# A change to a kernel

A Trainium2 kernel in Tile for eight cores. Each change is traced through the code before it is run; then its result is given, and at the end why.

## The inputs

From the reference program:

~~~python
kernel_name = 'mk_perceiver_d1_seqx_r4_2cb2ee'
~~~

The reference program's inputs, by name, type and shape, before any split over the cores:

~~~text
x: bfloat16 [16, 64, 1024]
ctx_4096: bfloat16 [16, 1024, 1024]
L0_xattn_Wq: bfloat16 [1024, 1024]
L0_xattn_Wk: bfloat16 [1024, 256]
L0_xattn_Wv: bfloat16 [1024, 256]
L0_xattn_Wo: bfloat16 [1024, 1024]
L0_attn_wq: bfloat16 [1024, 1024]
L0_attn_bq: bfloat16 [1024]
L0_attn_wk: bfloat16 [1024, 256]
L0_attn_bk: bfloat16 [256]
L0_attn_wv: bfloat16 [1024, 256]
L0_attn_bv: bfloat16 [256]
L0_ffn_w_gate: bfloat16 [2752, 1024]
L0_ffn_w_up: bfloat16 [2752, 1024]
L0_ffn_w_down: bfloat16 [1024, 2752]
L0_ffn_s_gate: bfloat16 [1]
L0_ffn_s_up: bfloat16 [1]
L0_ffn_s_down: bfloat16 [1]
~~~

## The kernel

This version passes the check below. Parts that the changes do not touch are left out, as marked.

~~~python
import math
import numpy as np
from concourse import bass, mybir
from concourse.masks import make_identity
from concourse.kernels.custom_comms.mesh import tile_mesh_allgather_device
BF = mybir.dt.bfloat16
HF = mybir.dt.float16
F32 = mybir.dt.float32
U16 = mybir.dt.uint16
ALU = mybir.AluOpType
ACT = mybir.ActivationFunctionType
AX = mybir.AxisListType
# ... lines 13 to 15 left out
SM_SCALE = 32 ** -0.5
# ... lines 17 to 27 left out
def _tables():
# ... lines 29 to 36 left out
    return np.concatenate([rot, np.cos(ang)[:, d].T, np.sin(ang)[:, d].T], axis=1).astype(np.float32)
def kernel(tc, ins, outs):
    nc = tc.nc
    pe, dve, act, pool = nc.tensor, nc.vector, nc.scalar, nc.gpsimd
    ctx = ins["ctx_4096"]
    tab_d = nc.inline_tensor(_tables())
    act.preload_act_table_set("natural_log_exp_and_others")
    cm = tc.sbuf_pool(name="const", bufs=1)
    cst = cm.__enter__()
    cm2 = tc.sbuf_pool(name="shared", bufs=1)
    sb = cm2.__enter__()
    cm3 = tc.psum_pool(name="ps", bufs=1)
    ps = cm3.__enter__()
    at = {}
    top = [0]
    def place(key, nbytes):
        at[key] = top[0]
        top[0] += (nbytes + 31) // 32 * 32
    for key, nbytes in (
        ("xs", 2048), ("xlnqn", 2048), ("lnT", 2048), ("brow", 3072), ("tabf", 1024), ("isc", 2048), ("t1", 4096), ("t2", 4096), ("pk", 2 * NPK),
        ("KT0", 2048), ("KT1", 2048), ("V0", 2112), ("V1", 2112), ("cn1", 8192), ("cn2", 8192), ("cT0", 8192),
        ("cn0", 8192), ("cT1", 8192), ("wk", 4096), ("wv", 4096),
        ("KT2", 2048), ("KT3", 2048), ("V2", 2112), ("V3", 2112), ("qT", 2048), ("pT", 8192), ("swk", 4096), ("swv", 4096),
    ):
# ... lines 61 to 67 stand in the diff
    def sh(key, shape, dt, name=None, bufs=1):
        return sb.tile(shape, dt, name=name or key, tag=name or key, bufs=bufs, offset=at[key])
    def kv(tag="kv"):
        return ps.tile([128, 512], F32, name="p" + tag, tag=tag, bufs=2)
    def kvb(dt=BF, tag="kv"):
        return ps.tile([128, 1024], dt, name="pb" + tag, tag=tag, bufs=2)
    ident = cst.tile([128, 128], BF, name="ident")
    make_identity(nc, ident[:])
    eps = cst.tile([128, 1], F32, name="eps")
    dve.memset(eps[:], EPS)
    xs = sh("xs", [128, 1024], BF)
    wk = sh("wk", [128, 8, 256], BF)
    wv = sh("wv", [128, 8, 256], BF)
    cn = []
    def load_ctx(ch, n=1):
        t = sh(f"cn{ch % 3}", [128, 4, 1024], BF, f"ctx{ch}")
        cn.append(t)
        b, h = divmod(ch, 2)
        src = ctx[b, h * 512:(h + 1) * 512, :].rearrange("(a p) d -> p a d", p=128)
        for i in range(0, 4, 4 // n):
            if ch == 0 and i == 1:
                nc.sync.dma_start(out=xs[:], in_=ins["x"].rearrange("b q d -> (b q) d"))
            nc.sync.dma_start(out=t[:, i:i + 4 // n], in_=src[:, i:i + 4 // n])
    def big(name):
        return cst.tile([128, 2, 4, 1024], BF, name=name, tag="wbig", bufs=3)
    def load_perm(t, w):
        for c in range(2):
            for r in range(4):
                nc.sync.dma_start(out=t[:, c, r], in_=w.rearrange("(c jj r d) n -> c r jj d n", c=2, jj=4, r=4)[c, r])
    load_ctx(0, 4)
    nc.sync.dma_start(out=wk[:], in_=ins["L0_xattn_Wk"].rearrange("(a p) n -> p a n", p=128))
    nc.sync.dma_start(out=wv[:], in_=ins["L0_xattn_Wv"].rearrange("(a p) n -> p a n", p=128))
    wq = cst.tile([128, 8, 1024], BF, name="wq", tag="wbig", bufs=3)
    nc.sync.dma_start(out=wq[:], in_=ins["L0_xattn_Wq"].rearrange("(a p) n -> p a n", p=128))
    load_ctx(1)
    wn = []
    wnat = cst.tile([128, 2 * 3072 + NI], BF, name="wnat", tag="wnpk")
    for nm in ("L0_ffn_w_gate", "L0_ffn_w_up"):
# ... lines 106 to 108 left out
        nc.sync.dma_start(out=t[:, 0:2], in_=ins[nm][0:256].rearrange("(a p) d -> p a d", p=128))
        nc.sync.dma_start(out=t[0:88, 2], in_=ins[nm][256:344])
        wn.append(t)
    wdn = wnat[:, 6144:6144 + NI]
    nc.sync.dma_start(out=wdn, in_=ins["L0_ffn_w_down"][:, :])
    load_ctx(2)
    load_ctx(3)
    wraw0 = big("wraw0")
    load_perm(wraw0, ins["L0_xattn_Wo"])
    swk = sh("swk", [128, 2, 4, 256], BF)
    load_perm(swk, ins["L0_attn_wk"])
    swv = sh("swv", [128, 2, 4, 256], BF)
    load_perm(swv, ins["L0_attn_wv"])
    tabf = sh("tabf", [128, 256], F32)
    nc.sync.dma_start(out=tabf[:], in_=tab_d[:])
    brow = sh("brow", [1, 1536], BF)
    bq_src = ins["L0_attn_bq"].rearrange("(o c jj r d) -> o c jj r d", o=1, c=2, jj=4, r=4)
    for c in range(2):
        for r in range(4):
            m = c * 4 + r
            pool.dma_start(out=brow[:, m * 128:(m + 1) * 128].rearrange("p (jj d) -> p jj d", jj=4), in_=bq_src[:, c, :, r])
    pool.dma_start(out=brow[:, 1024:1280], in_=ins["L0_attn_bk"].rearrange("(o n) -> o n", o=1))
    pool.dma_start(out=brow[:, 1280:1536], in_=ins["L0_attn_bv"].rearrange("(o n) -> o n", o=1))
    sc3 = cst.tile([128, 3], BF, name="sc3")
    for i, nm in enumerate(("L0_ffn_s_gate", "L0_ffn_s_up", "L0_ffn_s_down")):
        pool.dma_start(out=sc3[:, i:i + 1], in_=ins[nm].rearrange("(o n) -> o n", o=1).to_broadcast([128, 1]))
    def permute(dst, src):
        dv = dst.rearrange("p k (c r jj d) -> p (k c) r jj d", c=2, r=4, jj=4)
        sv = src.rearrange("p k (c jj r d) -> p (k c) jj r d", c=2, jj=4, r=4)
        for r in range(4):
            dve.tensor_copy(dv[:, :, r], sv[:, :, :, r])
    identh = cst.tile([128, 128], HF, name="identh")
    dve.tensor_copy(identh[:], ident[:])
    identf = cst.tile([128, 128], F32, name="identf")
    dve.tensor_copy(identf[:], ident[:])
    onesf = cst.tile([128, 128], F32, name="onesf")
    dve.memset(onesf[:], 1.0)
    avg = cst.tile([128, 128], BF, name="avg")
    dve.memset(avg[:], 1.0 / 1024)
    ones = cst.tile([128, 128], BF, name="ones")
    dve.memset(ones[:], 1.0)
    isc = sh("isc", [128, 8, 128], BF)
    for j in range(8):
        dve.tensor_scalar(isc[:, j], ident[:], float(4 ** j), None, op0=ALU.mult)
    xT = cst.tile([128, 8, 128], BF, name="xT")
# ... lines 154 to 174 stand in the diff
        permute(xp[:].rearrange("p (o n) -> p o n", o=1), xs[:].rearrange("p (o n) -> p o n", o=1))
        for m in range(8):
            pe.transpose(p[:, m * 128:(m + 1) * 128], xp[:, m * 128:(m + 1) * 128], ident[:])
        dve.tensor_copy(xT[:], p[:].rearrange("p (a b) -> p a b", a=8))
        dve.tensor_copy(rotm[:], tabf[:, 0:128])
        dve.tensor_copy(cs[:], tabf[:, 128:256].rearrange("p (a b) -> p a b", a=2))
    bcol = cst.tile([128, 10], F32, name="bcol")
    bvb = cst.tile([128, 128], F32, name="bvb")
    def spread_biases():
        p = kv()
        for m in range(10):
            pe.matmul(p[:, m:m + 1], lhsT=brow[:, m * 128:(m + 1) * 128], rhs=ones[0:1, 0:1], start=True, stop=True)
        dve.tensor_copy(bcol[:], p[:, 0:10])
        p = kv()
        for c in range(2):
# ... lines 190 to 197 stand in the diff
                pe.matmul(p[:], lhsT=lnT[:, k], rhs=wq[:, k, c * 512:(c + 1) * 512], start=k == 0, stop=k == 7)
            dve.tensor_copy(qn[:, c].rearrange("p r jj d -> p jj r d"), p[:].rearrange("p (jj r d) -> p jj r d", jj=4, r=4))
        p = kvb(HF)
        for m in range(8):
            pe.transpose(p[:, m * 128:(m + 1) * 128], qn[:, m // 4, m % 4].rearrange("p jj d -> p (jj d)"), identh[:])
        for c in range(2):
            dve.tensor_copy(qT[:, c].rearrange("p b r q -> p r b q"), p[:, c * 512:(c + 1) * 512].rearrange("p (r b q) -> p r b q", r=4, b=2))
    KT = [sh(f"KT{i}", [128, 2, 512], HF) for i in range(4)]
    V = [sh(f"V{i}", [128, 4, 8, 33], HF) for i in range(4)]
    for i in range(4):
        pool.memset(V[i][:, :, :, 32:33], 1.0)
    done = set()
    def wait(*keys):
        while not done.issuperset(keys):
            yield None
    def kv_chunk(ch):
        cT = sh(f"cT{ch % 2}", [128, 8, 512], BF, f"cT_{ch}")
        for a in range(4):
            p = kvb()
            for k in range(8):
                pe.transpose(p[:, k * 128:(k + 1) * 128], cn[ch][:, a, k * 128:(k + 1) * 128], ident[:])
            dve.tensor_copy(cT[:, :, a * 128:(a + 1) * 128], p[:].rearrange("p (a b) -> p a b", a=8))
            yield 0.55, 0.1
        for c in range(2):
            p = kv()
            for k in range(8):
                pe.matmul(p[:], lhsT=wk[:, k, c * 128:(c + 1) * 128], rhs=cT[:, k], start=k == 0, stop=k == 7)
            act.copy(KT[ch][:, c], p[:])
            yield 2.1, 0
        for g in range(2):
            p = kv()
# ... lines 229 to 233 left out
        done.add(f"kv{ch}")
    def attn(acc, b, h):
        ch = b * 2 + h
        for c in range(2):
            for g in range(2):
                s4 = ps.tile([128, 4, 512], F32, name="s4", tag="s4", bufs=1)
                for a in range(2):
                    for jj in range(4):
                        q0 = jj * 32
                        pe.matmul(
                            s4[:, jj, a * 256:(a + 1) * 256],
                            lhsT=KT[ch][q0:q0 + 32, c, (g * 2 + a) * 128:(g * 2 + a + 1) * 128],
                            rhs=qT[q0:q0 + 32, c, b], start=True, stop=True, tile_position=(q0, 0),
                        )
                pT = sh("pT", [128, 4, 2, 256], BF, "pT", 2)
                act.activation(pT[:].rearrange("p j a q -> p j (a q)"), s4[:], ACT.Exp, scale=SM_SCALE)
                for jj in range(4):
                    for rp in range(2):
                        for a in range(2):
                            pe.matmul(
                                acc[c][:, jj * 2 + rp], lhsT=pT[:, jj, a, rp * 128:(rp + 1) * 128],
                                rhs=V[ch][:, g * 2 + a, c * 4 + jj], start=(h == 0 and g == 0 and jj == 0 and rp == 0 and a == 0),
                                stop=(h == 1 and g == 1 and jj == 3 and rp == 1 and a == 1),
                            )
                yield 0.9, 1.7
    def new_acc():
        return [ps.tile([128, 8, 33], F32, name="acc", tag="acc", bufs=2) for _ in range(2)]
    asum = cst.tile([128, 9], F32, name="asum")
    asums = cst.tile([128, 8, 4], F32, name="asums")
    mine = cst.tile([128, 4], F32, name="mine")
    pk = sh("pk", [128, NPK], U16)
    pieces = [(i, a, wnat[:, i * 3072 + a * 1024:i * 3072 + min((a + 1) * 1024, NI if i == 2 else 3072)]) for i in range(3) for a in range(3)]
    def ffn_stats():
        dve.memset(mine[:, 3:4], 0.0)
        for i, a, src in pieces:
            if a == 1:
                dve.tensor_reduce(asum[:, i * 3 + a:i * 3 + a + 1], src, axis=AX.X, op=ALU.add, apply_absolute_value=True)
            else:
                junk = sh("t1", [128, 1024], BF, "junk", 2)
                act.activation(junk[:, 0:src.shape[1]], src, ACT.Abs, accum_out=asum[:, i * 3 + a:i * 3 + a + 1])
        dve.tensor_reduce(mine[:, 0:3], asum[:].rearrange("p (i a) -> p i a", i=3), axis=AX.X, op=ALU.add)
        tile_mesh_allgather_device(tc, asums[:], mine[:], "R P F -> S P R F", replica_groups=GROUPS)
    thr = cst.tile([128, 2, 3], F32, name="thr")
    wm = cst.tile([128, 3], F32, name="wm")
    got = {}
    def ffn_pack():
        s8 = cst.tile([128, 4], F32, name="s8")
        dve.tensor_reduce(s8[:], asums[:].rearrange("p r f -> p f r"), axis=AX.X, op=ALU.add)
        p = kv()
        pe.matmul(p[:, 0:4], lhsT=onesf[:], rhs=s8[:], start=True, stop=True)
        dve.tensor_scalar(wm[:], p[:, 0:3], 1.0 / (NI * 1024), None, op0=ALU.mult)
        dve.tensor_scalar(thr[:, 0], wm[:], EPS, 0.5, op0=ALU.add, op1=ALU.mult)
        dve.tensor_scalar(thr[:, 1], wm[:], EPS, -0.5, op0=ALU.add, op1=ALU.mult)
        yield 0.1, 0.5
        for i, a, src in pieces:
            n = src.shape[1]
            t1 = sh("t1", [128, 1024], BF, "t1", 2)
            t2 = sh("t2", [128, 1024], BF, "t2", 2)
            if i < 2:
                o1, o2, si = [t[:].rearrange(f"p (c {o}) -> p c {o2}", c=2, r=4, jj=4) for t, o, o2 in
                              ((t1, "r jj d", "jj r d"), (t2, "r jj d", "jj r d"))] + [src.rearrange("p (c jj r d) -> p c jj r d", c=2, jj=4, r=4)]
# ... lines 295 to 297 left out
            for u1, u2, w in halves:
                dve.tensor_scalar(u1, w, thr[:, 1, i:i + 1], 3.0, op0=ALU.is_lt, op1=ALU.mult)
                dve.tensor_scalar(u2, w, thr[:, 0, i:i + 1], None, op0=ALU.is_gt)
            dve.tensor_tensor(t1[:, 0:n], t1[:, 0:n], t2[:, 0:n], op=ALU.add)
            p = kv()
# ... lines 303 to 305 left out
                    pe.matmul(p[:, 0:rows], lhsT=t1[0:rows, m * 128:(m + 1) * 128], rhs=isc[0:rows, m, 0:rows], start=m == 0, stop=m == 7)
                o0 = i * 344 + a * 128
                dve.tensor_copy(pk[:, o0:o0 + rows], p[:, 0:rows])
            else:
                js = [0, 1, 2, 3, 5, 4] if a == 2 else list(range(8))
                for j in js:
                    rows = min(128, n - j * 128)
                    pe.matmul(p[0:rows, 0:128], lhsT=t1[:, j * 128:j * 128 + rows], rhs=isc[:, j], start=j == 0, stop=j == js[-1])
                dve.tensor_copy(pk[:, 688 + a * 128:688 + (a + 1) * 128], p[:, 0:128])
            yield 0.4, 0.6
# ... lines 316 to 321 stand in the diff
        return kv()
    def bc(ap, n=8):
        return ap.rearrange("p (o q) -> p o q", o=1).to_broadcast([128, n, 64])
    def mean_of(src, p):
        for m in range(8):
            pe.matmul(p, lhsT=avg[:], rhs=src[:, m], start=m == 0, stop=m == 7)
    def center(src, hold):
        xb = wt([128, 8, 64], BF, "xb", 2, "b8")
        act.copy(xb[:], src)
        yield 0, 0.7
        p = kv()
        mean_of(xb, p[:, 0:64])
        d = wt([128, 8, 64], F32, "dcen", 2)
        dve.tensor_tensor(d[:], src, bc(p[:, 0:64]), op=ALU.subtract)
        sq = wt([128, 8, 64], BF, "sq", 2, "b8")
        act.activation(sq[:], d[:], ACT.Square)
        yield 0.25, 1.5
        p = kv()
        mean_of(sq, p[:, 0:64])
        r = wt([128, 64], F32, "rstd", 2)
        act.activation(r[:], p[:, 0:64], ACT.Ln, bias=eps[:])
        act.activation(r[:], r[:], ACT.Exp, scale=-0.5)
        hold.extend((d, r))
        yield 0.25, 0.1
    x2a = cst.tile([128, 8, 2, 64], F32, name="x2a")
    xqT = cst.tile([128, 8, 2, 64], BF, name="xqT")
    beta = cst.tile([128, 2, 64], F32, name="beta")
    A = {}
# ... lines 350 to 364 stand in the diff
            for rp in range(2):
                i = c * 2 + rp
                pe.transpose(p[:, i * 128:(i + 1) * 128], A[b][:, c, rp].rearrange("p jj d -> p (jj d)"), identh[:])
        dve.tensor_copy(aT[:], p[:, 0:512].rearrange("p (m q) -> p m q", m=8))
        yield 0.25, 0.7
        wov = wo[:].rearrange("p c r n -> p (c r) n")
        p = cp()
        for m in range(8):
            for k in range(8):
                pe.matmul(p[:, m * 64:(m + 1) * 64], lhsT=wov[:, k, m * 128:(m + 1) * 128], rhs=aT[:, k], start=k == 0, stop=k == 7)
        x1T = wt([128, 8, 64], F32, "x1T")
        dve.tensor_tensor(x1T[:], p[:].rearrange("p (m q) -> p m q", m=8), xT[:, :, b * 64:(b + 1) * 64], op=ALU.add)
        yield 1.9, 0.8
        hold = []
        yield from center(x1T[:], hold)
        d, r = hold
        xn = wt([128, 8, 64], HF, "xn", 2, "h8")
        dve.tensor_tensor(xn[:], d[:], bc(r[:]), op=ALU.mult)
        yield 0, 1.0
        swqv = swq[:].rearrange("p c r n -> p (c r) n")
        swkv = swk[:].rearrange("p c r n -> p (c r) n")
        swvv = swv[:].rearrange("p c r n -> p (c r) n")
        u = wt([128, 10, 64], HF, "u")
        p = cp()
# ... lines 389 to 391 left out
        dve.tensor_tensor(u[:, 0:8], p[:].rearrange("p (m q) -> p m q", m=8), bcol[:, 0:8].rearrange("p (m o) -> p m o", o=1).to_broadcast([128, 8, 64]), op=ALU.add)
        p = cp()
# ... lines 394 to 396 left out
        dve.tensor_tensor(u[:, 8:10], p[:, 0:128].rearrange("p (m q) -> p m q", m=2), bcol[:, 8:10].rearrange("p (m o) -> p m o", o=1).to_broadcast([128, 2, 64]), op=ALU.add)
        yield 2.6, 0.9
        qk = wt([128, 10, 64], HF, "qk")
        t1 = wt([128, 10, 64], HF, "rt1")
        dve.tensor_tensor(t1[:], u[:], bc(cs[:, 0], 10), op=ALU.mult)
        for lo, hi in ((0, 8), (8, 10)):
            p = cp()
            pe.matmul(p[:, 0:(hi - lo) * 64], lhsT=rotm[:], rhs=u[:, lo:hi].rearrange("p m q -> p (m q)"), start=True, stop=True)
            dve.tensor_tensor(qk[:, lo:hi], p[:, 0:(hi - lo) * 64].rearrange("p (m q) -> p m q", q=64), bc(cs[:, 1], hi - lo), op=ALU.mult)
        dve.tensor_tensor(qk[:], t1[:], qk[:], op=ALU.add)
        yield 0.4, 0
        Vs = wt([128, 4, 32], HF, "Vs")
        p = cp()
        for c in range(2):
            o = p[c * 64:(c + 1) * 64, 0:128]
            for k in range(8):
                pe.matmul(o, lhsT=xn[:, k], rhs=swvv[:, k, c * 128:(c + 1) * 128], start=k == 0, stop=k == 7, tile_position=(0, c * 64))
# ... lines 414 to 441 stand in the diff
        yield from center(x2a[:, :, b], hold)
        d, r = hold
        ab = wt([128, 8, 64], BF, "ab", 2, "b8")
        act.activation(ab[:], d[:], ACT.Abs)
        p = cp()
        mean_of(ab, p[:, 0:64])
        dve.tensor_tensor(beta[:, b], p[:, 0:64], r[:], op=ALU.mult)
        be = wt([128, 64], F32, "be")
        dve.tensor_scalar(be[:], beta[:, b], EPS, 1.0 / math.sqrt(7.0), op0=ALU.add, op1=ALU.mult)
        kq = wt([128, 64], F32, "kq")
        dve.reciprocal(kq[:], be[:])
        dve.tensor_tensor(kq[:], kq[:], r[:], op=ALU.mult)
        q1 = wt([128, 8, 64], F32, "q1", tag="ao")
        dve.tensor_tensor(q1[:], d[:], bc(kq[:]), op=ALU.mult)
        dve.tensor_scalar(q1[:], q1[:], MAGIC, MAGIC, op0=ALU.add, op1=ALU.subtract)
        dve.tensor_scalar(xqT[:, :, b], q1[:], -8.0, 7.0, op0=ALU.max, op1=ALU.min)
        done.add(f"chain{b}")
        yield 0.25, 3.0
    clock = [0.0]
    def run(streams):
        while streams:
            ready = [x for x in streams if x[2] <= clock[0]]
            if not ready:
                clock[0] = min(x[2] for x in streams)
                continue
            x = min(ready, key=lambda x: x[1])
            try:
                step = next(x[0])
            except StopIteration:
                streams.remove(x)
                continue
            if step is None:
                x[2] = clock[0] + 0.25
            else:
                clock[0] += step[0]
# ... lines 477 to 485 stand in the diff
            yield from kv_chunk(ch)
    acc = {}
    def attn_stream():
        for b in range(2):
            acc[b] = new_acc()
            for h in range(2):
                yield from wait("q", f"kv{b * 2 + h}")
# ... lines 493 to 498 stand in the diff
        yield from wait("kv1")
        transpose_x()
        yield 0.6, 0.5
        spread_biases()
        yield 0.4, 0.5
        wo = wts["wo"] = big("wo")
        permute(wo[:].rearrange("p c r n -> p (c r) n"), wraw0[:].rearrange("p c r n -> p (c r) n"))
        yield 0, 3
        wraw1 = big("wraw1")
# ... lines 508 to 513 stand in the diff
        ffn_stats()
        yield from wait("kv1")
        yield from ffn_pack()
# ... lines 517 to 523 stand in the diff
    def unpack_stream():
        yield from wait("pack", "kv2", "fill", "attn0")
# ... lines 526 to 532 stand in the diff
            if m == 7:
# ... lines 534 to 549 stand in the diff
        zm6 = sh("zm6", [128, 6, 64], F32)
        dve.memset(z[64:128, 21], 0.0)
        for gi, (g0, g1) in enumerate(groups):
            n = g1 - g0
            p = ps.tile([128, 2, 256], F32, name="gu", tag="acc", bufs=2)
            for blk in range(g0, g1):
                rows = 128 if blk < 21 else 64
                for i in range(2):
                    for m in range(8):
                        pe.matmul(p[0:rows, i, (blk - g0) * 64:(blk - g0 + 1) * 64], lhsT=wg[i][m][:].rearrange("p r n -> p (r n)")[:, blk * 128:blk * 128 + rows], rhs=xqT[:, m, b], start=m == 0, stop=m == 7)
            for lo, hi, rows in ([(0, n, 128)] if g1 < 22 else [(0, n - 1, 128), (n - 1, n, 64)]):
                r = sh("rl", [128, 256], F32, "rl", 2)
                w = (hi - lo) * 64
                act.activation(r[0:rows, 0:w], p[0:rows, 0, lo * 64:hi * 64], ACT.Relu, scale=gs[0:rows, 0:1])
                act.activation(r[0:rows, 0:w], r[0:rows, 0:w], ACT.Square)
                dve.scalar_tensor_tensor(z[0:rows, g0 + lo:g0 + hi].rearrange("p a q -> p (a q)"), p[0:rows, 1, lo * 64:hi * 64], gs[0:rows, 1:2], r[0:rows, 0:w], op0=ALU.mult, op1=ALU.mult)
# ... lines 566 to 572 stand in the diff
        dve.tensor_tensor(b3[:], beta[:, b], beta[:, b], op=ALU.mult)
        dve.tensor_tensor(b3[:], b3[:], beta[:, b], op=ALU.mult)
        p = ps.tile([128, 512], F32, name="pm", tag="acc", bufs=2)
        pe.transpose(p[0:64, 0:128], zm[:], identf[:])
        zt = sh("zt", [64, 1], F32)
        dve.tensor_reduce(zt[:], p[0:64, 0:128], axis=AX.X, op=ALU.max)
        zb = sh("zb", [64, 128], F32)
        dve.tensor_copy(zb[:], zt[:].to_broadcast([64, 128]))
        p2 = ps.tile([128, 512], F32, name="pm", tag="acc", bufs=2)
        pe.transpose(p2[:, 0:64], zb[:], identf[0:64, 0:64])
        gam = sh("gam", [128, 2, 64], F32, "gam", 2)
        dve.tensor_tensor(gam[:], bc(p2[:, 0:64], 2), bc(b3[:], 2), op=ALU.mult)
        kz = sh("kz", [128, 64], F32, "kz", 2)
# ... lines 586 to 602 stand in the diff
                pe.transpose(p[c * 64:(c + 1) * 64, r * 128:(r + 1) * 128], x2a[:, c * 4 + r, b], identf[:], tile_position=(0, c * 64))
        dve.tensor_copy(x2[:].rearrange("p jj r d -> p r jj d"), p[:].rearrange("p (r jj d) -> p r jj d", r=4, jj=4))
        return x2[:].rearrange("p jj r d -> p (jj r d)")
    def down(b, iq, ys, x2):
        p = ps.tile([128, 512], F32, name="yd", tag="s4", bufs=1)
        for k in range(22):
            rows = 128 if k < 21 else 64
            for h in range(2):
                pe.matmul(p[h * 64:(h + 1) * 64], lhsT=iq[0:rows, k], rhs=wd[k // 8][0:rows, k % 8, h * 512:(h + 1) * 512], start=k == 0, stop=k == 21, tile_position=(0, h * 64))
        y = cst.tile([128, 512], BF, name="y", tag="b8", bufs=2)
        dve.scalar_tensor_tensor(y[:], p[:], ys[:], x2, op0=ALU.mult, op1=ALU.add)
        ya = cst.tile([128, 8, 512], BF, name="ya", tag="wnpk")
# ... lines 615 to 639 stand in the diff
~~~

## The check

Each version is built for the chip and then run in the instruction-level simulator with its race detector on. The run must end, and the outputs must be finite and agree with the reference within bounds. A version can fail by a data race, a semaphore race, a deadlock, NaN or inf, wrong values, a read of memory that it has not written, or a refusal by the build. The simulator fills memory that was never written with NaN and refuses most reads of bytes that still belong to an earlier tile. Tile gives a tile its slot at its first write; tiles of one tag take their slots in the order in which the code first writes them, while other ready work may be reordered; a deadlock over slots is found when the kernel is built. The race detector takes semaphore waits and drains, with what follows from them, as order. Queue order serves between TensorE's matmuls and transposes, except in the row-tile case below; on another engine it does not order a compute instruction's write after an earlier compute instruction's read, whatever the distance. It also counts as data races, when nothing orders them, two engines on one PSUM bank and 32-partition quadrant, reads included; two matmuls from different row tiles of one tiling mode into one bank and quadrant; and two Pool instructions in which different Q7 cores both read or both write the same 16 partitions, the cores being counted from each operand's start partition. A wait on an engine's compute instruction covers its earlier compute instructions. Most reads of SBUF or PSUM bytes last written under another tensor's name are refused, padding included.

## Change 1, to the kernel above

~~~diff
--- before.py
+++ after.py
@@ -61,7 +61,7 @@
         place(key, nbytes)
     top[0] = 0
     for key, nbytes in [(f"wg{i}_{m}", 5504) for m in range(8) for i in range(2)] + [
-        ("z", 5632), ("zm6", 1536), ("rl", 2048), ("x2", 2048), ("zb", 512), ("gam", 1024), ("b3", 256), ("zm", 256), ("kz", 512), ("zt", 64), ("ys", 64),
+        ("z", 5632), ("zm6", 1536), ("rl", 2048), ("x2", 4096), ("zb", 512), ("gam", 1024), ("b3", 256), ("zm", 256), ("kz", 512), ("zt", 64), ("ys", 64),
     ]:
         place(key, nbytes)
     at["iq0"], at["iq1"] = max(top[0], at["swk"]), max(top[0], at["swk"]) + 2816
@@ -154,21 +154,20 @@
     rotm = cst.tile([128, 128], HF, name="rotm")
     cs = cst.tile([128, 2, 64], HF, name="cs")
     lnT = sh("lnT", [128, 8, 128], HF)
-    def norm_x():
-        st = cst.tile([128, 2, 6], F32, name="st")
+    def norm_x(xs, xln, lnT):
+        st = cst.tile([128, 2, 6], F32, name="st", tag="st")
         for i in range(2):
             dve.bn_stats(st[:, i], xs[:, i * 512:(i + 1) * 512])
-        mv = cst.tile([128, 2], F32, name="mv")
+        mv = cst.tile([128, 2], F32, name="mv", tag="mv")
         dve.bn_aggr(mv[:], st[:])
-        rs = cst.tile([128, 1], F32, name="rs")
+        rs = cst.tile([128, 1], F32, name="rs", tag="rs")
         act.activation(rs[:], mv[:, 1:2], ACT.Ln, bias=eps[:])
         act.activation(rs[:], rs[:], ACT.Exp, scale=-0.5)
-        xln = sh("xlnqn", [128, 1024], HF, "xln")
-        dve.tensor_scalar(xln[:], xs[:], mv[:, 0:1], rs[:], op0=ALU.subtract, op1=ALU.mult)
+        dve.tensor_scalar(xln, xs, mv[:, 0:1], rs[:], op0=ALU.subtract, op1=ALU.mult)
         p = kvb(HF)
         for k in range(8):
             pe.transpose(p[:, k * 128:(k + 1) * 128], xln[:, k * 128:(k + 1) * 128], identh[:])
-        dve.tensor_copy(lnT[:], p[:].rearrange("p (a b) -> p a b", a=8))
+        dve.tensor_copy(lnT, p[:].rearrange("p (a b) -> p a b", a=8))
     def transpose_x():
         p = kvb()
         xp = sh("lnT", [128, 1024], BF, "xp")
@@ -190,8 +189,7 @@
             pe.matmul(p[c * 64:(c + 1) * 64, 0:128], lhsT=ones[0:1, 0:64], rhs=brow[:, 1280 + c * 128:1280 + (c + 1) * 128], start=True, stop=True, tile_position=(0, c * 64))
         dve.tensor_copy(bvb[:], p[:, 0:128])
     qT = sh("qT", [128, 2, 2, 4, 64], HF)
-    def q_proj():
-        qn = sh("xlnqn", [128, 2, 4, 4, 32], HF, "qn")
+    def q_proj(lnT, wq, qn, qT):
         for c in range(2):
             p = kv()
             for k in range(8):
@@ -316,6 +314,23 @@
         pka = got["pka"] = cst.tile([128, 8, NPK], U16, name="pka", tag="wnpk")
         tile_mesh_allgather_device(tc, pka[:], pk[:], "R P F -> S P R F", replica_groups=GROUPS)
         done.add("pack")
+    recs = cst.tile([128, 2, 2, 8], F32, name="recs")
+    okc = cst.tile([128, 8], F32, name="okc")
+    def in_range(rec, i):
+        n = rec.shape[1]
+        t = cst.tile([128, 2, 256], F32, name="rng", tag="rng")
+        pool.tensor_scalar(t[:, 0, 0:n], rec, 1e-15, None, op0=ALU.is_ge)
+        pool.tensor_scalar(t[:, 1, 0:n], rec, 1e15, None, op0=ALU.is_le)
+        pool.tensor_tensor(t[:, 0, 0:n], t[:, 0, 0:n], t[:, 1, 0:n], op=ALU.mult)
+        dve.tensor_reduce(okc[:, i:i + 1], t[:, 0, 0:n], axis=AX.X, op=ALU.add)
+    def unsafe():
+        p = kv()
+        pe.matmul(p[:, 0:8], lhsT=onesf[:], rhs=okc[:], start=True, stop=True)
+        n = cst.tile([1, 1], F32, name="okn")
+        dve.tensor_reduce(n[:], p[0:1, 0:8], axis=AX.X, op=ALU.add)
+        f = cst.tile([1, 1], mybir.dt.int32, name="okf")
+        dve.tensor_scalar(f[:], n[:], float(128 * (4 * 8 + 4 * 256)), None, op0=ALU.is_lt)
+        return nc.values_load(f[0:1, 0:1], min_val=0, max_val=1) > 0
     def wt(shape, dt, name, bufs=1, tag=None):
         return cst.tile(shape, dt, name=name, tag=tag or name, bufs=bufs)
     def cp():
@@ -350,15 +365,15 @@
     def normalise(acc, b, c):
         if c == 0:
             A[b] = wt([128, 2, 2, 4, 32], HF, "A", 2, "h8")
-        rec = wt([128, 8], F32, "rec", 2)
-        dve.reciprocal(rec[:], acc[:, :, 32])
+        rec = recs[:, b, c]
+        dve.reciprocal(rec, acc[:, :, 32])
         dve.tensor_tensor(
             A[b][:, c].rearrange("p rp jj d -> p jj rp d"),
             acc[:, :, 0:32].rearrange("p (jj rp) d -> p jj rp d", jj=4),
-            rec[:].rearrange("p (jj rp o) -> p jj rp o", jj=4, o=1).to_broadcast([128, 4, 2, 32]), op=ALU.mult,
+            rec.rearrange("p (jj rp o) -> p jj rp o", jj=4, o=1).to_broadcast([128, 4, 2, 32]), op=ALU.mult,
         )
-    def chain(b):
-        wo, swq = wts["wo"], wts["swq"]
+    def chain(b, W, guarded=False):
+        wo, swq, swk, swv = (W[k] for k in ("wo", "swq", "swk", "swv"))
         aT = wt([128, 8, 64], HF, "aT", 2, "h8")
         p = kvb(HF)
         for c in range(2):
@@ -414,28 +429,32 @@
         dve.tensor_tensor(Vs[:].rearrange("p h d -> p (h d)"), p[:, 0:128], bvb[:], op=ALU.add)
         done.add(f"qkv{b}")
         yield 0.6, 1.0
-        pS = wt([128, 4, 256], BF, "pS", 2, "dcen")
-        s4 = ps.tile([128, 4, 512], F32, name="s4", tag="s4", bufs=1)
-        for c in range(2):
-            for jj in range(4):
-                q0 = jj * 32
-                pe.matmul(
-                    s4[c * 64:(c + 1) * 64, jj, 0:256], lhsT=qk[q0:q0 + 32, 8 + c],
-                    rhs=qk[q0:q0 + 32, c * 4:(c + 1) * 4].rearrange("p m q -> p (m q)"), start=True, stop=True, tile_position=(q0, c * 64),
-                )
-        act.activation(pS[:], s4[:, :, 0:256], ACT.Exp, scale=SM_SCALE)
-        yield 0.3, 1.2
         ao = wt([128, 8, 64], F32, "ao")
-        for c in range(2):
-            p = cp()
-            h0 = c * 64
-            for jj in range(4):
-                pe.matmul(p[jj * 32:(jj + 1) * 32, 0:256], lhsT=Vs[h0:h0 + 64, jj], rhs=pS[h0:h0 + 64, jj], start=True, stop=True, tile_position=(h0, jj * 32))
-                pe.matmul(p[jj * 32:(jj + 1) * 32, 256:512], lhsT=ones[h0:h0 + 64, 0:32], rhs=pS[h0:h0 + 64, jj], start=True, stop=True, tile_position=(h0, jj * 32))
-            rc = wt([128, 256], F32, "rc")
-            act.activation(rc[:], p[:, 256:512], ACT.Ln)
-            act.activation(rc[:], rc[:], ACT.Exp, scale=-1.0)
-            dve.tensor_tensor(ao[:, c * 4:(c + 1) * 4].rearrange("p m q -> p (m q)"), p[:, 0:256], rc[:], op=ALU.mult)
+        if guarded:
+            self_attn_guarded(qk, Vs, ao)
+        else:
+            pS = wt([128, 4, 256], BF, "pS", 2, "dcen")
+            s4 = ps.tile([128, 4, 512], F32, name="s4", tag="s4", bufs=1)
+            for c in range(2):
+                for jj in range(4):
+                    q0 = jj * 32
+                    pe.matmul(
+                        s4[c * 64:(c + 1) * 64, jj, 0:256], lhsT=qk[q0:q0 + 32, 8 + c],
+                        rhs=qk[q0:q0 + 32, c * 4:(c + 1) * 4].rearrange("p m q -> p (m q)"), start=True, stop=True, tile_position=(q0, c * 64),
+                    )
+            act.activation(pS[:], s4[:, :, 0:256], ACT.Exp, scale=SM_SCALE)
+            yield 0.3, 1.2
+            for c in range(2):
+                p = cp()
+                h0 = c * 64
+                for jj in range(4):
+                    pe.matmul(p[jj * 32:(jj + 1) * 32, 0:256], lhsT=Vs[h0:h0 + 64, jj], rhs=pS[h0:h0 + 64, jj], start=True, stop=True, tile_position=(h0, jj * 32))
+                    pe.matmul(p[jj * 32:(jj + 1) * 32, 256:512], lhsT=ones[h0:h0 + 64, 0:32], rhs=pS[h0:h0 + 64, jj], start=True, stop=True, tile_position=(h0, jj * 32))
+                rc = wt([128, 256], F32, "rc")
+                act.activation(rc[:], p[:, 256:512], ACT.Ln)
+                act.activation(rc[:], rc[:], ACT.Exp, scale=-1.0)
+                in_range(rc[:], 4 + b * 2 + c)
+                dve.tensor_tensor(ao[:, c * 4:(c + 1) * 4].rearrange("p m q -> p (m q)"), p[:, 0:256], rc[:], op=ALU.mult)
         dve.tensor_tensor(x2a[:, :, b], x1T[:], ao[:], op=ALU.add)
         yield 0.5, 2.4
         hold = []
@@ -477,9 +496,9 @@
                 x[2] = clock[0] + step[1]
     def keys_stream():
         yield from kv_chunk(0)
-        norm_x()
+        norm_x(xs[:], sh("xlnqn", [128, 1024], HF, "xln")[:], lnT[:])
         yield 0.5, 0
-        q_proj()
+        q_proj(lnT[:], wq, sh("xlnqn", [128, 2, 4, 4, 32], HF, "qn")[:], qT[:])
         done.add("q")
         yield 4.8, 0
         for ch in (1, 2, 3):
@@ -493,6 +512,7 @@
                 yield from attn(acc[b], b, h)
             for c in range(2):
                 normalise(acc[b][c], b, c)
+                in_range(recs[:, b, c], b * 2 + c)
             done.add(f"attn{b}")
     wts = {}
     def fill_stream():
@@ -508,6 +528,7 @@
         load_perm(wraw1, ins["L0_attn_wq"])
         swq = wts["swq"] = big("swq")
         permute(swq[:].rearrange("p c r n -> p (c r) n"), wraw1[:].rearrange("p c r n -> p (c r) n"))
+        wts["swk"], wts["swv"] = swk, swv
         done.add("fill")
     def pack_stream():
         yield from wait("kv0")
@@ -517,7 +538,7 @@
     def chain_stream():
         for b in range(2):
             yield from wait(f"attn{b}", "fill")
-            yield from chain(b)
+            yield from chain(b, wts)
     wg = [[None] * 8 for _ in range(2)]
     wd = []
     gs = cst.tile([128, 3], F32, name="gs")
@@ -526,7 +547,6 @@
         s3 = cst.tile([128, 3], F32, name="s3")
         dve.tensor_tensor(s3[:], wm[:], sc3[:], op=ALU.mult)
         dve.tensor_scalar(gs[:], s3[:], 0.5, None, op0=ALU.mult)
-        pka = got["pka"]
         for m in range(8):
             if m == 5:
                 yield from wait("kv3")
@@ -534,16 +554,17 @@
                 yield from wait("attn1")
             for i in range(2):
                 wg[i][m] = sh(f"wg{i}_{m}", [128, 8, 344], BF)
-                dve.tensor_scalar(wg[i][m][:].bitcast(U16), pka[:, :, i * 344:(i + 1) * 344], 14 - 2 * m, 0xC000, op0=ALU.logical_shift_left, op1=ALU.bitwise_and)
+                unpack_wg(i, m)
                 yield 0, 0.9
         done.add("wg")
-        yield from wait("qkv1")
+    def unpack_wg(i, m):
+        dve.tensor_scalar(wg[i][m][:].bitcast(U16), got["pka"][:, :, i * 344:(i + 1) * 344], 14 - 2 * m, 0xC000, op0=ALU.logical_shift_left, op1=ALU.bitwise_and)
+    def unpack_wd():
         for w in range(3):
             wd.append(cst.tile([128, 8, 1024], BF, name=f"wd{w}", tag="wbig", bufs=3))
             for j in range(8 if w < 2 else 6):
-                dve.tensor_scalar(wd[w][:, j].rearrange("p (r n) -> p r n", r=8).bitcast(U16), pka[:, :, 688 + w * 128:688 + (w + 1) * 128], 14 - 2 * j, 0xC000, op0=ALU.logical_shift_left, op1=ALU.bitwise_and)
+                dve.tensor_scalar(wd[w][:, j].rearrange("p (r n) -> p r n", r=8).bitcast(U16), got["pka"][:, :, 688 + w * 128:688 + (w + 1) * 128], 14 - 2 * j, 0xC000, op0=ALU.logical_shift_left, op1=ALU.bitwise_and)
                 yield 0, 0.4
-        done.add("wd")
     groups = [(0, 4), (4, 8), (8, 12), (12, 16), (16, 20), (20, 22)]
     def gate_up(b, hold):
         z = sh("z", [128, 22, 64], F32)
@@ -566,7 +587,7 @@
             dve.tensor_reduce(zm6[:, gi], z[:, g0:g1].rearrange("p a q -> p q a"), axis=AX.X, op=ALU.max, apply_absolute_value=True)
             yield 1.9, 0
         hold.extend((z, zm6))
-    def quant(b, z, zm6):
+    def quant(b, z, zm6, iq, ys):
         zm = sh("zm", [128, 64], F32)
         dve.tensor_reduce(zm[:], zm6[:].rearrange("p a q -> p q a"), axis=AX.X, op=ALU.max)
         b3 = sh("b3", [128, 64], F32)
@@ -586,17 +607,14 @@
         dve.tensor_scalar(kz[:], gam[:, 0], EPS, 1.0 / 127.0, op0=ALU.add, op1=ALU.mult)
         dve.reciprocal(kz[:], kz[:])
         dve.tensor_tensor(kz[:], kz[:], b3[:], op=ALU.mult)
-        iq = sh(f"iq{b}", [128, 22, 64], BF)
         for lo, hi in ((0, 8), (8, 16), (16, 22)):
             dve.tensor_tensor(z[:, lo:hi], z[:, lo:hi], bc(kz[:], hi - lo), op=ALU.mult)
             dve.tensor_scalar(iq[:, lo:hi], z[:, lo:hi], MAGIC, MAGIC, op0=ALU.add, op1=ALU.subtract)
         pg = ps.tile([128, 512], F32, name="pm", tag="acc", bufs=2)
         pe.matmul(pg[:, 0:1], lhsT=gam[:].rearrange("p h q -> p (h q)"), rhs=onesf[:, 0:1], start=True, stop=True)
-        ys = sh("ys", [128, 1], F32, "ys", 2)
         dve.tensor_scalar(ys[:], pg[:, 0:1], gs[:, 2:3], 1.0 / (127.0 * 128.0), op0=ALU.mult, op1=ALU.mult)
-        return iq, ys
     def residual(b):
-        x2 = sh("x2", [128, 4, 4, 32], F32)
+        x2 = sh("x2", [128, 4, 4, 32], F32, "x2", 2)
         p = ps.tile([128, 512], F32, name="pm", tag="acc", bufs=2)
         for c in range(2):
             for r in range(4):
@@ -615,25 +633,123 @@
         tile_mesh_allgather_device(tc, ya[:], y[:], "R P F -> S P R F", replica_groups=GROUPS)
         for h in range(2):
             nc.sync.dma_start(out=outs[0].rearrange("(r b) q (h n) -> b h q r n", b=2, h=2)[b, h], in_=ya[h * 64:(h + 1) * 64])
+    def gated(b):
+        hold = []
+        yield from gate_up(b, hold)
+        if not iqs[b]:
+            iqs[b] = (sh(f"iq{b}", [128, 22, 64], BF), sh("ys", [128, 1], F32, "ys", 2))
+        quant(b, *hold, *iqs[b])
+        yield 0, 0
+    iqs = [None, None]
+    def ffn0_stream():
+        yield from wait("chain0", "wg")
+        yield from gated(0)
+    def self_attn_guarded(qk, Vs, ao):
+        for c in range(2):
+            h0 = c * 64
+            for rp in range(2):
+                po = ps.tile([128, 512], F32, name="po", tag="acc", bufs=2)
+                for jj in range(4):
+                    q0 = jj * 32
+                    p = kv()
+                    pe.matmul(p[:, 0:64], lhsT=qk[q0:q0 + 32, c * 4 + rp * 2:c * 4 + rp * 2 + 2].rearrange("p m q -> p (m q)"), rhs=qk[q0:q0 + 32, 8 + c], start=True, stop=True, tile_position=(q0, 0))
+                    nm = wt([128, 2], F32, "gnm", 2)
+                    dve.tensor_reduce(nm[:, 0:1], p[:, 0:64], axis=AX.X, op=ALU.max)
+                    dve.tensor_scalar(nm[:, 1:2], nm[:, 0:1], -SM_SCALE, None, op0=ALU.mult)
+                    P = wt([128, 64], F32, "gP", 2)
+                    den = wt([128, 2], F32, "gden", 2)
+                    act.activation(P[:], p[:, 0:64], ACT.Exp, bias=nm[:, 1:2], scale=SM_SCALE, accum_out=den[:, 0:1])
+                    dve.reciprocal(den[:, 1:2], den[:, 0:1])
+                    Pn = wt([128, 64], BF, "gPn", 2)
+                    dve.tensor_scalar(Pn[:], P[:], den[:, 1:2], None, op0=ALU.mult)
+                    pt = kvb()
+                    pe.transpose(pt[h0:h0 + 64, 0:128], Pn[:], ident[:], tile_position=(0, h0))
+                    PT = wt([128, 128], BF, "gPT", 2)
+                    dve.tensor_copy(PT[h0:h0 + 64], pt[h0:h0 + 64, 0:128])
+                    pe.matmul(po[q0:q0 + 32, 0:128], lhsT=Vs[h0:h0 + 64, jj], rhs=PT[h0:h0 + 64], start=True, stop=True, tile_position=(h0, q0))
+                dve.tensor_copy(ao[:, c * 4 + rp * 2:c * 4 + rp * 2 + 2].rearrange("p m q -> p (m q)"), po[:, 0:128])
+    def redo():
+        s = [wg[i][m][:].rearrange("p r n -> p (r n)") for m in range(8) for i in range(2)]
+        xg, xln, lnt = s[0][:, 0:1024], s[1][:, 0:1024].bitcast(HF), s[2][:, 0:1024].bitcast(HF).rearrange("p (a b) -> p a b", a=8)
+        nc.sync.dma_start(out=xg, in_=ins["x"].rearrange("b q d -> (b q) d"))
+        wkg, wvg = (s[i][:, 0:2048].rearrange("p (a n) -> p a n", a=8) for i in (3, 4))
+        nc.sync.dma_start(out=wkg, in_=ins["L0_xattn_Wk"].rearrange("(a p) n -> p a n", p=128))
+        nc.sync.dma_start(out=wvg, in_=ins["L0_xattn_Wv"].rearrange("(a p) n -> p a n", p=128))
+        wqg = cst.tile([128, 8, 1024], BF, name="wqg", tag="wbig", bufs=3)
+        nc.sync.dma_start(out=wqg[:], in_=ins["L0_xattn_Wq"].rearrange("(a p) n -> p a n", p=128))
+        qTg = s[5][:, 0:1024].bitcast(HF).rearrange("p (c b r q) -> p c b r q", c=2, b=2, r=4)
+        norm_x(xg, xln, lnt)
+        q_proj(lnt, wqg, s[1][:, 0:1024].bitcast(HF).rearrange("p (c r jj d) -> p c r jj d", c=2, r=4, jj=4), qTg)
+        cng, cTg = s[6][:, 0:1024], s[7][:, 0:1024].rearrange("p (a b) -> p a b", a=8)
+        KTg = s[8][:, 0:2048].bitcast(HF).rearrange("p (c n) -> p c n", c=2)
+        Vg = s[9][:, 0:2112].bitcast(HF).rearrange("p (a h d) -> p a h d", a=8, h=8)
+        Pg, PTg = s[10][:, 0:1024], s[11][:, 0:1024].rearrange("p (a b) -> p a b", a=8)
+        pool.memset(Vg[:, :, :, 32:33], 1.0)
+        for b in range(2):
+            for a in range(8):
+                nc.sync.dma_start(out=cng, in_=ctx[b, a * 128:(a + 1) * 128, :])
+                p = kvb()
+                for k in range(8):
+                    pe.transpose(p[:, k * 128:(k + 1) * 128], cng[:, k * 128:(k + 1) * 128], ident[:])
+                dve.tensor_copy(cTg, p[:].rearrange("p (a b) -> p a b", a=8))
+                for c in range(2):
+                    p = kv()
+                    for k in range(8):
+                        pe.matmul(p[:, 0:128], lhsT=wkg[:, k, c * 128:(c + 1) * 128], rhs=cTg[:, k], start=k == 0, stop=k == 7)
+                    act.copy(KTg[:, c, a * 128:(a + 1) * 128], p[:, 0:128])
+                p = kv()
+                for k in range(8):
+                    pe.matmul(p[:, 0:256], lhsT=cTg[:, k], rhs=wvg[:, k], start=k == 0, stop=k == 7)
+                dve.tensor_copy(Vg[:, a, :, 0:32], p[:, 0:256].rearrange("p (h d) -> p h d", h=8))
+            for c in range(2):
+                for jj in range(4):
+                    q0 = jj * 32
+                    for rp in range(2):
+                        s4 = ps.tile([128, 4, 512], F32, name="s4", tag="s4", bufs=1)
+                        for h in range(2):
+                            pe.matmul(s4[:, h], lhsT=qTg[q0:q0 + 32, c, b, rp * 2:rp * 2 + 2].rearrange("p r q -> p (r q)"), rhs=KTg[q0:q0 + 32, c, h * 512:(h + 1) * 512], start=True, stop=True, tile_position=(q0, 0))
+                        nm = wt([128, 2], F32, "gnm", 2)
+                        dve.tensor_reduce(nm[:, 0:1], s4[:, 0:2], axis=AX.XY, op=ALU.max)
+                        dve.tensor_scalar(nm[:, 1:2], nm[:, 0:1], -SM_SCALE, None, op0=ALU.mult)
+                        act.activation(Pg.rearrange("p (h n) -> p h n", h=2), s4[:, 0:2], ACT.Exp, bias=nm[:, 1:2], scale=SM_SCALE)
+                        pt = kvb()
+                        for a in range(8):
+                            pe.transpose(pt[:, a * 128:(a + 1) * 128], Pg[:, a * 128:(a + 1) * 128], ident[:])
+                        dve.tensor_copy(PTg, pt[:].rearrange("p (a b) -> p a b", a=8))
+                        po = ps.tile([128, 512], F32, name="po", tag="acc", bufs=2)
+                        for a in range(8):
+                            pe.matmul(po[:, 0:33], lhsT=PTg[:, a], rhs=Vg[:, a, c * 4 + jj], start=a == 0, stop=a == 7)
+                        den = wt([128, 2], F32, "gden", 2)
+                        dve.reciprocal(den[:, 0:1], po[:, 32:33])
+                        dve.tensor_scalar(A[b][:, c, rp, jj], po[:, 0:32], den[:, 0:1], None, op0=ALU.mult)
+        W = {}
+        for nm, key in (("L0_xattn_Wo", "wo"), ("L0_attn_wq", "swq")):
+            raw = big("raw_" + key)
+            load_perm(raw, ins[nm])
+            W[key] = big("g_" + key)
+            permute(W[key][:].rearrange("p c r n -> p (c r) n"), raw[:].rearrange("p c r n -> p (c r) n"))
+        for i, (nm, key) in enumerate((("L0_attn_wk", "swk"), ("L0_attn_wv", "swv"))):
+            W[key] = s[12 + i][:, 0:2048].rearrange("p (c r n) -> p c r n", c=2, r=4)
+            load_perm(W[key], ins[nm])
+        for b in range(2):
+            for _ in chain(b, W, True):
+                pass
+        for i in range(2):
+            for m in range(8):
+                unpack_wg(i, m)
+        for _ in gated(0):
+            pass
     def ffn_stream():
-        yield from wait("chain0", "wg")
-        hold = []
-        yield from gate_up(0, hold)
-        q0 = quant(0, *hold)
-        yield 0, 0
-        yield from wait("wd")
-        down(0, *q0, residual(0))
-        yield 6.3, 0
-        yield from wait("chain1")
-        hold = []
-        yield from gate_up(1, hold)
-        q1 = quant(1, *hold)
-        yield 0, 0
-        down(1, *q1, residual(1))
-        yield 6.3, 0
+        yield from gated(1)
     run([[g, p, t] for g, p, t in (
         (attn_stream(), 0, 8), (chain_stream(), 1, 0), (fill_stream(), 2, 0), (pack_stream(), 3, 0),
-        (unpack_stream(), 4, 0), (keys_stream(), 5, 8), (ffn_stream(), 6, 0))])
+        (unpack_stream(), 4, 0), (keys_stream(), 5, 8), (ffn0_stream(), 6, 0))])
+    with tc.If(unsafe()):
+        redo()
+    res = [residual(b) for b in range(2)]
+    run([[unpack_wd(), 0, clock[0]], [ffn_stream(), 1, clock[0]]])
+    for b in range(2):
+        down(b, *iqs[b], res[b])
     cm3.__exit__(None, None, None)
     cm2.__exit__(None, None, None)
     cm.__exit__(None, None, None)
~~~

### Trace

1. Hunks in order.
   - `x2` region grows from 2048 to 4096 bytes, moving every later key and `iq0`/`iq1`.
   - `norm_x` and `q_proj` take their operands as arguments; `st`, `mv`, `rs` get tags.
   - New `recs`, `okc`, `in_range` (Pool and DVE, tag `rng`) and `unsafe` (TensorE, DVE, a register load).
   - `normalise` writes `recs` in place of a two-slot `rec`.
   - `chain` takes `W` and a `guarded` flag. `in_range` is called on `rc`.
   - `keys_stream` and `chain_stream` pass the new arguments; `attn_stream` gains a call of `in_range` on `recs`, and `fill_stream` puts `swk` and `swv` into `wts`.
   - `unpack_wg` and `unpack_wd` are split out; the waits on `qkv1` and `wd` go.
   - `quant` receives `iq` and `ys`; `residual` uses two `x2` slots.
   - New `gated`, `self_attn_guarded` and `redo`. `redo` sits under `tc.If(unsafe())`, touching tags `wbig`, `s4`, `acc`, `kv`, `h8`, `b8`, the `wg` tiles and `A[b]`.
   - The tail runs both residuals, then `unpack_wd` and `ffn_stream`, then both `down` calls.

2. Placement. NPK is 688 + 3·128 = 1072 by the slices printed, so `pk` is 2144 bytes. First list up to `swk`: 22624 through `pk`, 30944 after V1, 55520 after cT0, 71904 after cT1, 80096 after `wv`, 88416 after V3, 98656 after `pT`. `swk` is 98656–102752 and `swv` ends at 106848. Second list: 16·5504 = 88064, plus 5632 + 1536 + 2048 + 4096 + 512 + 1024 + 256 + 256 + 512 + 64 + 64 = 16000, giving 104064. So `iq0` is at 104064 and `iq1` at 106880, ending at 109696, about 2 KiB more than before. Two `x2` tiles of 4·4·32·4 = 2048 bytes fit 4096. Does `x2` lie on something still needed? It spans 97280–101376, over `pT` and `swk`; its writer `residual` now stands after both chains, so those readers are earlier in code. The placement holds.

3. `in_range`. `rec` is `recs[:, b, c]`, shape [128, 8], or `rc[:]`, shape [128, 256]; both are in SBUF, so Pool may read them. The `rng` tile is [128, 2, 256] and only columns 0:n are written and read. `pool.tensor_tensor` reads the two Pool results at the same partitions, so each core reads what it wrote itself. The output rewrites the first input exactly in place. `dve.tensor_reduce` follows, with its wait from Tile. Nothing fails there.

4. `okc` coverage. Columns: `b * 2 + c` gives 0, 1, 2, 3 and `4 + b * 2 + c` gives 4 to 7. All eight are written before `unsafe` reads `okc[:]`. The full count is 128·(4·8 + 4·256) = 135168, and the sums are small integers in fp32. `f` is written before `values_load` reads it. The guard's value is sound.

5. Operands in `redo` taken from `wg`: `s[0][:, 0:1024]` of 8·344 = 2752 BF elements. `Vg` is 2112 = 8·8·33, `wkg` 2048 = 8·256, `KTg` 2048 = 2·1024. All fit. Writers precede reads: `xg` by DMA, `xln` by DVE, `qTg` by `q_proj`, `Vg` ones column by Pool memset. These tiles are live until `gate_up(1)`, and each holds its own region, so keeping them costs no slot.

6. `wbig`, three slots. Main run: `wq`, `wraw0`, `wo`, `wraw1`, `swq`. In `redo`: `wqg`, `raw_wo`, `g_wo`, `raw_swq`, `g_swq`, then `wd0` to `wd2`. `raw_swq` takes a slot once `wqg` or its like is finished; `g_swq` follows `raw_wo`. `redo` uses its own `W`, so the earlier `wo` and `swq` end with the main chains. No cycle there.

7. `wnpk`: `wnat`, then `pka`, then `ya`. `got["pka"]` is read by `unpack_wg` in `redo` and by `unpack_wd`, both before `down` writes `ya`. That order is free of a cycle.

8. The `h8` tag. `A[b] = wt([128, 2, 2, 4, 32], HF, "A", 2, "h8")`, `aT = wt([128, 8, 64], HF, "aT", 2, "h8")` and `xn = wt([128, 8, 64], HF, "xn", 2, "h8")` share two slots. Formerly the last access of `A[0]` was the transposes in `chain(0)`, and likewise for `A[1]`. Does the change move a last access? Yes, in `redo`: `dve.tensor_scalar(A[b][:, c, rp, jj], po[:, 0:32], den[:, 0:1], None, op0=ALU.mult)` writes the same tile objects, for b = 0 and 1, and `chain(b, W, True)` transposes them again. `normalise` is not called again, so no new `A` tile is made.

9. Slots by hand. A tile's release depends on all its accessors, so `A[0]`, from `normalise(acc, 0, 0)`, and `A[1]`, from its own `normalise`, are both held until the end of the `tc.If` that holds the guarded `chain(0)` and `chain(1)`.
   - `A[0]` takes slot 0.
   - `aT` of chain 0 takes slot 1 and is released after the `wo` matmuls; `xn` of chain 0 may then take slot 1, released after the V matmuls. `A[1]` may come between these, depending on the stream order.
   - `A[1]` takes slot 1 at its turn.
   - `aT` of main chain 1 comes after `A[1]`, since it copies transposes of `A[1]`. Slots 0 and 1 are both held by `A[0]` and `A[1]`.

   If `A[1]` precedes `aT` or `xn` of chain 0, the block only comes sooner.

10. Can either release come before that `aT`? The guarded accesses stand inside the `tc.If` body. That body is gated by `unsafe()`, which reads `okc[:]`, whose columns 6 and 7 come from `in_range(rc[:], 4 + b * 2 + c)` in main chain 1, downstream of `aT` of chain 1. So `aT` waits on the release of `A[0]` or `A[1]`, that waits on the body of the `If`, and that waits on `aT`. The cycle is closed in data, and no reordering avoids it. It does not depend on the branch being taken, because the accesses are traced either way. The build's slot check meets it.

11. Remaining places. `recs` and `x2a` are single untagged tiles of one slot each with no successor, so late accesses cost nothing. The `iqs[0]` tiles are reused in `redo`, where `if not iqs[b]` skips a new allocation; `ys` has two slots for two tiles. `x1T`, `ao` and `qk` are made anew in each chain. In `self_attn_guarded`, `po` (tag `acc`, two slots) and `p`, `pt` (tag `kv`) are short-lived. The removed waits on `qkv1` and `wd` are replaced by code position after the `If`. Lines left out do not alter the `h8` sequence printed.

12. Weighing. The guard, the count and the placement trace clean. The longer life of both `A` tiles against two `h8` slots is certain on every schedule and is found while the kernel is built, before any simulated read. The forecast is a deadlock over slots at the first `h8` tile that needs a slot after `A[0]` and `A[1]` hold both, at the latest `aT` of the second main chain.

Verdict before the run: it deadlocks (chance of passing: 4 in 100).

### Result

The version deadlocked.

~~~text
concourse.bass_interp.DeadlockException: Deadlock detected!
Tile ya_6187 (needed by I-6189, InstRemoteDMABroadcastHostgenTriggerAnt from custom_comms/mesh.py::135) is waiting for a slot of tag 'wnpk' of pool 'const' (bufs=1); all of that tag's slots are held by pka_1176.
Tile b3_2388 (needed by I-2389, InstTensorTensor from kernel.py::594) is waiting for a slot of tag 'b3' (without tag= or offset=, a tile's tag is its name) of pool 'shared' (bufs=1); live tiles on the bytes of that tag's free slots: swv_157.
Tile aT_1717 (needed by I-1723, InstTensorCopy from kernel.py::383) is waiting for a slot of tag 'h8' of pool 'const' (bufs=2); all of that tag's slots are held by A_1702, A_926.
Tile zm_2386 (needed by I-2387, InstTensorReduce from kernel.py::592) is waiting for a slot of tag 'zm' (without tag= or offset=, a tile's tag is its name) of pool 'shared' (bufs=1); live tiles on the bytes of that tag's free slots: swv_157.
If the tiles on a line above must be live at the same time, raise bufs= for their tag or give some of them another tag.
If tiles on the same bytes must be live at the same time, give one of them other bytes, for example with offset= or a larger ring window.
Core 0, ins I-1727, InstMatmult from kernel.py::389 deadlocked waiting for instruction I-1723, InstTensorCopy from kernel.py::383 to complete in instruction I-1727
Core 0, ins I-1728, InstMatmult from kernel.py::389 deadlocked waiting for instruction I-1723, InstTensorCopy from kernel.py::383 to complete in instruction I-1728
Core 0, ins I-1728, InstMatmult from kernel.py::389 deadlocked waiting for instruction I-1727, InstMatmult from kernel.py::389 to start in instruction I-1728
Core 0, ins I-1729, InstMatmult from kernel.py::389 deadlocked waiting for instruction I-1728, InstMatmult from kernel.py::389 to start in instruction I-1729
Core 0, ins I-1732, InstMatmult from kernel.py::389 deadlocked waiting for instruction I-1723, Ins
~~~

## Why change 1 failed

Another version passed the same check. Against the failing version:

~~~diff
--- before.py
+++ after.py
@@ -329,7 +329,7 @@
         n = cst.tile([1, 1], F32, name="okn")
         dve.tensor_reduce(n[:], p[0:1, 0:8], axis=AX.X, op=ALU.add)
         f = cst.tile([1, 1], mybir.dt.int32, name="okf")
-        dve.tensor_scalar(f[:], n[:], float(128 * (4 * 8 + 4 * 256)), None, op0=ALU.is_lt)
+        dve.tensor_scalar(f[:], n[:], float(128 * (4 * 8 + 4 * 256)), None, op0=ALU.is_ge)
         return nc.values_load(f[0:1, 0:1], min_val=0, max_val=1) > 0
     def wt(shape, dt, name, bufs=1, tag=None):
         return cst.tile(shape, dt, name=name, tag=tag or name, bufs=bufs)
@@ -686,6 +686,7 @@
         Pg, PTg = s[10][:, 0:1024], s[11][:, 0:1024].rearrange("p (a b) -> p a b", a=8)
         pool.memset(Vg[:, :, :, 32:33], 1.0)
         for b in range(2):
+            A[b] = s[14 + b][:, 0:512].bitcast(HF).rearrange("p (c rp jj d) -> p c rp jj d", c=2, rp=2, jj=4)
             for a in range(8):
                 nc.sync.dma_start(out=cng, in_=ctx[b, a * 128:(a + 1) * 128, :])
                 p = kvb()
~~~

The message's `h8` line names the blocked tile: `aT_1717` waits for a slot of tag `h8`, `bufs=2`, and both are held by `A_1702` and `A_926`. `A[b]` is made in `normalise` as `wt([128, 2, 2, 4, 32], HF, "A", 2, "h8")`. The change adds a later access to those same tiles: `redo` writes `A[b][:, c, rp, jj]`, and the guarded `chain(b, W, True)` transposes them. A tile is released after all its accessors, so both stay live into the `tc.If` body. That body depends on `unsafe()`, which reads `okc`; its columns 6 and 7 come from `rc` in main chain 1, downstream of that chain's `aT`. Hence `aT` waits on a release that waits on `aT`.

The `b3`, `zm` and `ya` lines are likely consequences: their holders `swv_157` and `pka_1176` have accessors still stuck behind this cycle.

In the kernel before the change, the last accesses of `A[0]` and `A[1]` were the transposes at the head of each chain, ahead of that chain's `aT` copy.

The second hunk of the repair cures it: `A[b]` is rebound to bytes of `s[14 + b]`, so the `h8` tiles end with the main chains. The first hunk inverts the guard and frees no slot.

On a chip. The build stops while the instructions are being ordered, so no program exists and nothing reaches a chip.

The trace in hindsight. The forecast was right. Steps 8 to 10 decided it, and the message names the same tile and both holders. Step 6 holds at "`raw_swq` takes a slot once `wqg` or its like is finished": if the three slots are taken in turn, main tiles `wraw1` and `swq` take slots 0 and 1, `wqg` 2, `raw_wo` 0, `g_wo` 1, `raw_swq` 2, so `raw_swq` follows `wqg`, and `g_swq` takes 0 after `raw_wo`, as stated. Step 2's sums recount to 104064 and 109696. Its reliance on `residual` standing after both chains holds in code order; the message's `b3` and `zm` waits on `swv_157` concern other bytes, 102912 to 103424, which lie inside `swv`. NPK in step 2 was inferred from printed slices, its defining line being left out.

To carry over. When a guarded fallback reuses a tile of a rotating tag, check whether its new last access depends, through the guard's condition, on a later tile of that tag that still needs a slot.
